# A change to a kernel

A Trainium2 kernel in raw Bass. Each change is traced through the code before it is run; then its result is given, and at the end why.

## The inputs

From the reference program:

~~~python
kernel_name = 'mk_gnn_ffn_d1_gnn_r32_b3fc09'
~~~

The reference program's inputs, by name, type and shape:

~~~text
x: float32 [10000, 768]
src: int32 [10000]
dst: int32 [10000]
L0_gnn_W_fc: float32 [64, 64]
L0_gnn_attn_l: float32 [12, 64]
L0_gnn_attn_r: float32 [12, 64]
L0_gnn_W_res: float32 [64, 64]
L0_ffn_slots: float32 [64, 768]
L0_ffn_scale: float32 [64]
L0_ffn_fc1_weight: float32 [64, 768, 96]
L0_ffn_fc1_bias: float32 [64, 96]
L0_ffn_fc2_weight: float32 [64, 96, 768]
L0_ffn_fc2_bias: float32 [64, 768]
L0_ffn_norm_weight: float32 [768]
~~~

## The kernel

This version passes the check below. Parts that the changes do not touch are left out, as marked.

~~~python
import concourse.bass as bass
from concourse import mybir
from concourse.alu_op_type import AluOpType as ALU
from contextlib import ExitStack
F32 = mybir.dt.float32
BF16 = mybir.dt.bfloat16
I32 = mybir.dt.int32
ACT = mybir.ActivationFunctionType
AX = mybir.AxisListType
P = 128
LAP = 6
# ... lines 12 to 19 stand in the diff
    def ring(self, depth):
        return self.slot % depth
    def div(self, depth):
        return self.lap * (LAP // depth) + self.slot // depth
    def after(self, depth):
        return not isinstance(self.t, int) or self.t >= depth
    def shift(self, by):
        over = (self.slot + by) // LAP
        return Step(self.t + by, self.lap + over, (self.slot + by) % LAP, P)
def ring_uses(tiles, depth, slot):
    return (tiles - slot + depth - 1) // depth
def walk(eng, full, unroll, tail_rows, body):
    for t in range(unroll):
        body(Step(t, 0, t, P))
    with eng.Fori(1, full // unroll) as lap:
        for k in range(unroll):
            body(Step(lap * unroll + k, lap, k, P))
    if tail_rows:
        body(Step(full, full // unroll, 0, tail_rows))
def build(nc, x, src, dst, w_cat, w_fc, attn, slots, scale, w1, b1t, w2, b2, norm_w, out):
    N, D = x.shape
    H, DH = attn.shape[1] // 2, w_fc.shape[0]
    S, _, F = w1.shape
    FULL, TAIL = N // P, N % P
    NT = FULL + 1
    C = D // P
    ET = 80
    EG = 4
    GROUPS = ET // EG
# ... lines 49 to 58 stand in the diff
    x1_dram = nc.dram_tensor("x1_dram", (N, D), F32).ap()
    ctx = ExitStack()
    with ctx:
        def sb(name, shape, dt=F32):
            return ctx.enter_context(nc.sbuf_tensor(name, shape, dt))
# ... lines 64 to 71 stand in the diff
        logits = sb("logits", [P, NT, S])
        src_i = sb("src_i", [P, ET], I32)
        dst_i = sb("dst_i", [P, ET], I32)
# ... lines 75 to 86 left out
        def scratch(name, shape, dt=F32):
            return ph.enter_context(nc.sbuf_tensor(name, shape, dt))
# ... lines 89 to 98 left out
        dst_ti = scratch("dst_ti", [P, ET], I32)
        hi_i = scratch("hi_i", [P, ET], I32)
# ... lines 101 to 106 stand in the diff
        scale_sb = scratch("scale_sb", [S, 1])
        s_norm = scratch("s_norm", [S, 4])
        xa = scratch("xa", [P, 6, D])
        ha = scratch("ha", [P, 2, D])
        haT = scratch("haT", [P, 2, D])
# ... lines 112 to 115 left out
        XR = 2 * EG
# ... lines 117 to 123 stand in the diff
        lk = scratch("lk", [P, EG, H])
# ... lines 125 to 127 left out
        smax = scratch("smax", [EG * H, P])
# ... lines 129 to 139 stand in the diff
        zo = scratch("zo", [P, 4, ROW])
# ... lines 141 to 144 left out
        rr = scratch("rr", [ET, ROW])
        ff = scratch("ff", [ET, ROW])
# ... lines 147 to 149 left out
        bwT = scratch("bwT", [ET, H, ET])
# ... lines 151 to 156 left out
        ph = ExitStack()
# ... lines 158 to 165 stand in the diff
        uT = scratch("uT", [P, D])
# ... lines 167 to 200 left out
        ps = ctx.enter_context(nc.psum_tensor("ps", [P, 8 * 512], F32))
        def bank(b, n=512, at=0):
            return ps[:, b * 512 + at:b * 512 + at + n]
        def sems(names):
            return [sem(n) for n in names.split()]
        s_in, s_edge_in, s_edge_pad, s_dstp, s_ident, s_pool = sems("s_in s_edge_in s_edge_pad s_dstp s_ident s_pool")
# ... lines 207 to 229 stand in the diff
            "g_init g_lt g_max g_new g_neg g_exp g_c g_cd g_back g_pg g_y g_l g_ym g_ya")
        f_in, f_d, f_p, f_a, f_h, f_y = sems("f_in f_d f_p f_a f_h f_y")
        f_w1 = [sem(f"f_w1_{i}") for i in range(4)]
        f_w2 = [sem(f"f_w2_{i}") for i in range(4)]
# ... lines 234 to 239 stand in the diff
            n = [start]
            def link(ins):
                n[0] += 1
                ins.then_inc(s, 1)
                eng.wait_ge(s, n[0])
# ... lines 245 to 247 left out
        def _(sp):
            sp.wait_ge(s_edge_pad, 2)
# ... lines 250 to 252 left out
                             lst[E_FULL * P:].rearrange("(a p) -> a p", a=1)).then_inc(s_edge_in, 16)
# ... lines 254 to 260 stand in the diff
            sp.wait_ge(s_edge_in, 64)
            sp.dma_start(dst_padded[:, :], e_dst[:, :]).then_inc(s_dstp, 16)
            def load_x(st):
# ... lines 264 to 270 stand in the diff
                sp.dma_start(dst_row[:, gb, :],
                             dst_padded[bass.ds(lap * 2 * EG + gb * EG, EG), :]
                             .rearrange("k p -> (k p)").partition_broadcast(P)).then_inc(e_row[gb], 16)
            def rows_out(lap, k):
                t = lap * XR + k
# ... lines 276 to 278 left out
                sp.dma_start(seg_rows[bass.ds(t * P, P), :], zo[:, k % 4, :]).then_inc(e_out[k % 4], 16)
# ... lines 280 to 323 left out
            def store_out(st):
                sp.wait_ge(o_o, st.t + 1)
                sp.dma_start(out[tile_rows(st), :], oo[0:st.rows, st.ring(3), :]).then_inc(o_out[st.ring(3)], 16)
            walk(sp, FULL, NU, TAIL, store_out)
            for i in range(3):
                sp.wait_ge(o_out[i], 16 * ring_uses(NT, 3, i))
        @block.gpsimd
# ... lines 331 to 336 stand in the diff
            g.memset(ones[:, :], 1.0).then_inc(s_pool, 1)
# ... lines 338 to 340 left out
            g.memset(table[:, :, :], 0.0).then_inc(s_pool, 1)
# ... lines 342 to 351 left out
            def rstd(st):
                b = st.ring(2)
                g.wait_ge(a_mv, st.t + 1)
                g.tensor_tensor(mva[:, b, 2:3], mva[:, b, 1:2], kc[:, 1:2], ALU.add).then_inc(a_ve, 1)
                g.wait_ge(a_ve, st.t + 1)
                g.tensor_tensor(mva[:, b, 3:4], mva[:, b, 2:3], kc[:, 0:1], ALU.pow).then_inc(a_rstd, 1)
# ... lines 358 to 401 stand in the diff
                                 in_offset=bass.IndirectOffsetOnAxis(ap=first_end[:, 0:1], axis=0)).then_inc(b_ff, 16)
            g.wait_ge(b_dve, 22)
            g.wait_ge(b_in, 16)
            g.indirect_dma_start(out=seg_rows[:, :], in_=ff[:, :], in_offset=None,
                                 out_offset=bass.IndirectOffsetOnAxis(ap=first_end[:, 0:1], axis=0)).then_inc(b_fix, 16)
            g.wait_ge(b_fix, 16)
# ... lines 408 to 423 stand in the diff
                u, r, s6 = st.t, st.ring(3), st.slot
                base = u * 6
                g.wait_ge(n_mv, u + 1)
                g.tensor_tensor(pw[:, 0:1], mvn[:, r, 1:2], kc[:, 2:3], ALU.mult).then_inc(n_pw, 1)
                g.wait_ge(n_pw, base + 1)
                g.tensor_tensor(pw[:, 1:2], pw[:, 0:1], kc[:, 3:4], ALU.add).then_inc(n_pw, 1)
# ... lines 430 to 457 left out
            for i in range(3):
                g.wait_ge(n_st[i], 16 * ring_uses(NT, 3, i))
            def load_x1(st):
# ... lines 461 to 463 left out
                g.dma_start(xo[0:st.rows, st.slot, :], x1_dram[tile_rows(st), :]).then_inc(o_x[st.slot], 16)
            walk(g, FULL, NU, TAIL, load_x1)
# ... lines 466 to 472 stand in the diff
            for i, m in enumerate((e_srcf, e_dstf, e_flag)):
                last = tr(bank(7, ET, i * ET), m[:, :], ident[0:ET, 0:ET])
            last.then_inc(s_pe, 1)
            pe.wait_ge(s_dve, 6)
# ... lines 477 to 479 left out
            pe.wait_ge(s_dve, 16)
# ... lines 481 to 495 stand in the diff
                pe.wait_ge(a_hh, st.t + 1)
                if st.after(2):
                    pe.wait_ge(a_ev, st.t - 1)
                for c in range(C):
                    last = tr(bank(2 * b, P, c * P), ha[:, b, c * P:(c + 1) * P], ident[:, :])
                last.then_inc(a_tr, 1)
# ... lines 502 to 506 left out
            def group(lap, gb, first):
# ... lines 508 to 520 left out
                for j in range(EG):
                    last = mm(ps[0:ET, 6 * 512:6 * 512 + P], hot_hi[:, gb, j, :], hot_lo[:, gb, j, :],
# ... lines 523 to 554 left out
            HH = H // 2
            for i in range(2):
                last = mm(ps[0:ET, i * 512:i * 512 + HH * ET], ones[0:ET, 0:ET],
                          bd[:, i * HH:(i + 1) * HH, :].rearrange("j h k -> j (h k)"), start=True, stop=True)
            last.then_inc(b_pe, 1)
            pe.wait_ge(b_act, 1)
            for h in range(H):
                at = (2 + h // HH) * 512 + (h % HH) * ET
                last = tr(ps[0:ET, at:at + ET], be[:, h, :], ident[0:ET, 0:ET])
# ... lines 564 to 579 stand in the diff
                if st.after(1):
                    pe.wait_ge(n_L, st.t)
                for c in range(C):
                    last = mm(bank(5, S), uT[:, c * P:(c + 1) * P], slT[:, c, :], start=(c == 0), stop=(c == C - 1))
                last.then_inc(n_lg, 1)
            def group_transpose(q, tiles, rows, first):
# ... lines 586 to 590 left out
                for j in range(tiles):
                    last = tr(ps[0:S, 6 * 512 + j * P:6 * 512 + j * P + rows], lg[0:rows, j, :],
# ... lines 593 to 602 left out
            def group_inputs(q, tiles, rows, s0, first):
# ... lines 604 to 606 left out
                for c in range(C):
                    for j in range(tiles):
                        last = mm(bank(7, S, c * S), uu[0:rows, s0 + j, c:D:C], pg[0:rows, j, :],
                                  start=(j == 0), stop=(j == tiles - 1))
                last.then_inc(g_y, 1)
# ... lines 612 to 635 stand in the diff
                last.then_inc(n_t3, 1)
                if k == 0 and st.after(3):
                    group_transpose(st.div(3) - 1, NG, P, isinstance(st.t, int) and st.t < 6)
# ... lines 639 to 645 stand in the diff
            group_back(QL - 1, NG, P)
            group_inputs(QL - 1, NG, P, NG, False)
            group_transpose(QL, 1, TAIL, False)
# ... lines 649 to 651 left out
            mm(bank(5, S), ones[0:S, :], cdiag[:, :], start=True, stop=True).then_inc(f_p, 1)
            pe.wait_ge(f_d, 3)
            def first_products(lap):
                for q in range(4):
                    pe.wait_ge(f_w1[q], 16 * (lap + 1))
                    for e in range(2):
                        s = lap * 8 + 2 * q + e
                        for c in range(C):
                            last = mm(ps[0:F, bass.ds(s, 1)], w1b[:, q, e, c * F:(c + 1) * F],
                                      yT[:, c, bass.ds(s, 1)], start=(c == 0), stop=(c == C - 1))
                    last.then_inc(f_h, 1)
            def second_products(lap):
                for q in range(4):
                    pe.wait_ge(f_w2[q], 16 * (lap + 1))
                    for e in range(2):
                        s = lap * 8 + 2 * q + e
                        for c in range(C):
                            last = mm(ps[:, bass.ds(512 + c * S + s, 1)], w2b[:, q, e, c * P:(c + 1) * P],
# ... lines 670 to 679 left out
            for c in range(C):
                last = tr(ps[0:S, 2 * 512 + c * P:2 * 512 + (c + 1) * P], y2T[:, c * S:(c + 1) * S], ident[:, :])
# ... lines 682 to 689 left out
            def out_step(st):
# ... lines 691 to 695 left out
                tr(ps[0:S, (4 + b) * 512:(4 + b) * 512 + P], ex[:, b, :], ident[:, :]).then_inc(o_t, 1)
# ... lines 697 to 699 left out
            walk(pe, FULL, NU, TAIL, out_step)
            mix(Step(FULL, FULL // NU, 0, P))
        @block.scalar
# ... lines 703 to 714 stand in the diff
                if st.after(2):
# ... lines 716 to 722 stand in the diff
                    table_out(st.t - 1 - NU, NU, P)
            act.wait_ge(s_pool, POOL_SET)
# ... lines 725 to 731 stand in the diff
            table_out(FULL, 1, TAIL)
            def group(lap, gb, first):
# ... lines 734 to 737 left out
                copy(flagT[:, 0:P], ps[0:EG * H, 4 * 512 + P:4 * 512 + 2 * P]).then_inc(e_flag_ev, 1)
# ... lines 739 to 743 left out
                for j in range(EG):
# ... lines 745 to 747 left out
                    copy(zo[:, j, D + H:ROW], eem[:, gb, 1, j, :]).then_inc(e_mcp, 1)
# ... lines 749 to 753 left out
            act.wait_ge(b_dve, 12)
# ... lines 755 to 765 stand in the diff
                act.wait_ge(g_neg, q + 1)
                if not first:
# ... lines 768 to 770 left out
                nc.scalar.activation(dT[:, 0:cols], ps[0:S, 6 * 512:6 * 512 + cols], ACT.Exp, bias=nneg[:, :],
                                     accum_out=dsum[:, :]).then_inc(g_exp, 1)
                nc.scalar.activation(cc[:, :], mrun[:, 1 - par, :], ACT.Exp, bias=nneg[:, :]).then_inc(g_c, 1)
# ... lines 774 to 780 stand in the diff
                nc.scalar.activation(usq[:, :], uu[:, st.slot, :], ACT.Square, accum_out=usum[:, r, :]).then_inc(n_sq, 1)
# ... lines 782 to 785 left out
                copy(uT[:, :], bank(0, D)).then_inc(n_ev3, 1)
                if st.after(1):
                    keep(st.shift(-1))
# ... lines 789 to 795 stand in the diff
            QL = FULL // NG
            group_exp(QL - 1, (QL - 1) % 2, NG * P, False)
            group_exp(QL, QL % 2, TAIL, False)
# ... lines 799 to 821 left out
        def _(dve):
            v = nc.vector
# ... lines 824 to 830 stand in the diff
            dve.wait_ge(s_copies, 2)
            link(v.tensor_scalar(e_flag[:, 1:P], e_eq[:, 1:P], -BIG, None, ALU.mult))
            dve.wait_ge(s_ident, 2)
            dve.wait_ge(s_pe, 2)
            v.tensor_copy(src_i[:, :], bank(7, ET)).then_inc(s_copies, 1)
            v.tensor_copy(flag_t[:, :], bank(7, ET, 2 * ET)).then_inc(s_copies, 1)
            v.tensor_scalar(dst_i[:, :], bank(7, ET, ET), float(N - 1), None, ALU.min).then_inc(s_copies, 1)
            v.tensor_copy(dst_ti[:, :], bank(7, ET, ET)).then_inc(s_copies, 1)
# ... lines 839 to 857 left out
            link(v.tensor_tensor(chain[:, :], chain[:, :], e_eq[:, 0:ET], ALU.mult))
            link(v.tensor_scalar(chain[:, :], chain[:, :], -1.0, BIG, ALU.add, ALU.mult))
            for half in range(2):
# ... lines 861 to 870 stand in the diff
            link(v.tensor_copy(slT[:, :, :].rearrange("p c s -> p (c s)"), bank(7, C * S)))
            def normalise(st):
                b = st.ring(2)
                dve.wait_ge(a_rstd, st.t + 1)
                if st.after(2):
                    dve.wait_ge(a_tr, st.t - 1)
                v.tensor_scalar(ha[:, b, :], xa[:, st.slot, :], mva[:, b, 0:1], mva[:, b, 3:4], ALU.subtract, ALU.mult)\
                    .then_inc(a_hh, 1)
                v.tensor_copy(table[:, bass.ds(st.t, 1), MEAN:RSTD + 1], mva[:, b, 0:4:3]).then_inc(a_mr, 1)
            def stats_step(st):
# ... lines 881 to 883 left out
                v.bn_stats(bna[:, b, 6:12], xa[:, st.slot, 512:D]).then_inc(a_bn, 1)
                dve.wait_ge(a_bn, st.t + 1)
                if st.after(2):
                    dve.wait_ge(a_mr, st.t - 1)
                if st.after(1):
                    normalise(st.shift(-1))
                v.bn_aggr(mva[:, b, 0:2], bna[:, b, :]).then_inc(a_mv, 1)
            walk(dve, FULL, NU, TAIL, stats_step)
            normalise(Step(FULL, FULL // NU, 0, P))
            dve.wait_ge(a_tab, NT)
            v.memset(flagT[:, P:P + 1], 0.0).then_inc(e_init, 1)
            v.memset(deg[:, :], 0.0).then_inc(e_init, 1)
            dve.wait_ge(e_init, 2)
# ... lines 897 to 904 stand in the diff
                                iota_f[:, :].unsqueeze(1).broadcast_to([P, EG, P]), ALU.is_equal)
                v.tensor_tensor(hot_hi[:, gb, :, :], hi_f[:, bass.ds(t0, EG)].unsqueeze(2).broadcast_to([P, EG, ET]),
                                iota_f[:, 0:ET].unsqueeze(1).broadcast_to([P, EG, ET]), ALU.is_equal).then_inc(e_hot, 1)
                dve.wait_ge(e_sc, n + 1)
                v.scalar_tensor_tensor(lk[:, :, :], sc[:, :, :], SLOPE, sc[:, :, :], ALU.mult, ALU.max).then_inc(e_lk, 1)
# ... lines 910 to 917 left out
                v.tensor_tensor_scan(smax[:, ::-1], flagT[:, P:0:-1], pmax[:, ::-1], -BIG,
                                     ALU.add, ALU.max).then_inc(e_sm, 1)
                dve.wait_ge(e_hist, n + 1)
                v.tensor_tensor(deg[:, :], deg[:, :], ps[0:ET, 6 * 512:6 * 512 + P], ALU.add).then_inc(e_deg, 1)
                dve.wait_ge(e_sm, n + 1)
                v.tensor_tensor(dif[:, :], ps[0:EG * H, 4 * 512:4 * 512 + P], smax[:, :], ALU.subtract).then_inc(e_dif, 1)
                if not early:
# ... lines 925 to 948 stand in the diff
                    v.reciprocal(rl[:, b, :], bank(2 * b + 1, H, D - 512)).then_inc(e_rl, 1)
                    if not first:
# ... lines 951 to 957 stand in the diff
                rows(1)
                sums(0)
                rows(2)
# ... lines 961 to 984 left out
            HH = H // 2
# ... lines 986 to 1003 left out
            link(v.tensor_tensor(bcf[:, :], bcf[:, :], ff[:, LC:LC + H], ALU.mult))
            dve.wait_ge(b_pe, 5)
# ... lines 1006 to 1012 stand in the diff
                                 btot[:, :].unsqueeze(2).broadcast_to([ET, H, DH]), ALU.mult))
            link(v.tensor_tensor(fz, fz, bzv, ALU.add))
# ... lines 1015 to 1019 left out
            def hh(st):
                r = st.ring(3)
                dve.wait_ge(n_x[r], 16 * st.div(3) + 16)
# ... lines 1023 to 1036 stand in the diff
                dve.wait_ge(n_tok, st.t + 1)
                if st.after(3):
                    dve.wait_ge(g_lt, st.div(3))
                    dve.wait_ge(n_keep, st.t - 2)
                v.tensor_scalar(lg[:, r, :], bank(5, S), tok[:, r, :], None, ALU.mult).then_inc(n_L, 1)
# ... lines 1042 to 1061 left out
            def group_sum(q):
# ... lines 1063 to 1066 left out
                v.tensor_tensor(yT[:, :, :].rearrange("p c s -> p (c s)"), ytmp[:, :, :].rearrange("p c s -> p (c s)"),
                                bank(7, C * S), ALU.add).then_inc(g_ya, 1)
            def node_step(st):
                r, k = st.ring(3), st.slot % NG
                tail = isinstance(st.t, int) and st.t == FULL
                if not tail:
                    hh(st.shift(1))
# ... lines 1074 to 1080 stand in the diff
                dve.wait_ge(n_bn, st.t + 1)
                if st.after(1):
                    logits_of(st.shift(-1))
                v.bn_aggr(mvn[:, r, :], bnn[:, :]).then_inc(n_mv, 1)
                if k == 2 and st.after(5):
                    group_scale(st.div(3) - 1, isinstance(st.t, int) and st.t < 6)
                if st.after(6):
                    dve.wait_ge(g_y, st.div(3) - 1)
# ... lines 1089 to 1096 stand in the diff
                    group_max(st.div(3) - 1, (st.slot // NG + 1) % 2, NG * P)
# ... lines 1098 to 1104 stand in the diff
            group_max(QL - 1, (QL - 1) % 2, NG * P)
            group_scale(QL - 1, False)
# ... lines 1107 to 1168 left out
~~~

## The check

Each version is built for the chip and then run in the instruction-level simulator with its race detector on. The run must end, and the outputs must be finite and agree with the reference within bounds. A version can fail by a data race, a semaphore race, a deadlock, NaN or inf, wrong values, a read of memory that it has not written, or a refusal by the build. The simulator fills memory that was never written with NaN and refuses most reads of bytes that still belong to an earlier tile. The race detector takes semaphore waits and drains, with what follows from them, as order. Queue order serves between TensorE's matmuls and transposes, except in the row-tile case below; on another engine it does not order a compute instruction's write after an earlier compute instruction's read, whatever the distance. It also counts as data races, when nothing orders them, two engines on one PSUM bank and 32-partition quadrant, reads included; two matmuls from different row tiles of one tiling mode into one bank and quadrant; and two Pool instructions in which different Q7 cores both read or both write the same 16 partitions, the cores being counted from each operand's start partition. A wait on an engine's compute instruction covers its earlier compute instructions. Most reads of SBUF or PSUM bytes last written under another tensor's name are refused, padding included.

## Change 1, to the kernel above

~~~diff
--- before.py
+++ after.py
@@ -12,8 +12,8 @@
 BIG = 1.0e38
 EPS = 1e-5
 SLOPE = 0.2
-TAB = 32
-A2, MEAN, RSTD = 12, 24, 25
+TAB = 16
+MEAN, RSTD = 12, 13
 class Step:
     def __init__(self, t, lap, slot, rows):
         self.t, self.lap, self.slot, self.rows = t, lap, slot, rows
@@ -49,10 +49,14 @@
     PAD_NODE = ET * P - 1
     ROW = D + 2 * H
     NU = LAP
+    FC = 2 * DH + 4
+    A1C, A2C = 2 * DH, 2 * DH + 2
+    WIDE = C * FC
     POOL_SET = 10
     NG = 3
     LAPS_E = ET // (2 * EG)
     E_FULL, E_TAIL = src.shape[0] // P, src.shape[0] % P
+    node_rows = nc.dram_tensor("node_rows", (N, WIDE), F32).ap()
     node_table = nc.dram_tensor("node_table", (N, TAB), F32).ap()
     seg_rows = nc.dram_tensor("seg_rows", (ET * P, ROW), F32).ap()
     dst_padded = nc.dram_tensor("dst_padded", (ET, P), I32).ap()
@@ -64,8 +68,8 @@
         def sem(name):
             return ctx.enter_context(nc.semaphore(name))
         ident = sb("ident", [P, P])
-        wcat = sb("wcat", [P, DH])
-        avec = sb("avec", [P, C * 2 * H])
+        wres = sb("wres", [P, P])
+        wfc = sb("wfc", [P, C, FC])
         slT = sb("slT", [P, C, S])
         wn = sb("wn", [P, D])
         table = sb("table", [P, NT + 1, TAB])
@@ -101,6 +105,8 @@
         lo_i = scratch("lo_i", [P, ET], I32)
         iota_i = scratch("iota_i", [P, P], I32)
         wfc2 = scratch("wfc2", [DH, 2 * DH])
+        wfcT = scratch("wfcT", [P, DH])
+        frow = scratch("frow", [P, 3, WIDE])
         attn_sb = scratch("attn_sb", [DH, 2 * H])
         slots_sb = scratch("slots_sb", [S, D])
         slots_sq = scratch("slots_sq", [S, D])
@@ -117,7 +123,6 @@
         dst_row = scratch("dst_row", [P, 2, EG * P], I32)
         ix_s = scratch("ix_s", [P, 2, EG], I32)
         ix_d = scratch("ix_d", [P, 2, EG], I32)
-        tg_s = scratch("tg_s", [P, 2, EG, TAB])
         tg_d = scratch("tg_d", [P, 2, EG, TAB])
         dsc = scratch("dsc", [P, 2, EG])
         sc = scratch("sc", [P, EG, H])
@@ -129,11 +134,10 @@
         dif = scratch("dif", [EG * H, P])
         eeT = scratch("eeT", [EG * H, P])
         eem = scratch("eem", [P, 2, 2, EG, H])
-        wt = scratch("wt", [P, 2, EG, H])
         hot_hi = scratch("hot_hi", [P, 2, EG, ET], BF16)
         hot_lo = scratch("hot_lo", [P, 2, EG, P], BF16)
         deg = scratch("deg", [ET, P])
-        xg = scratch("xg", [P, XR, D])
+        xg = scratch("xg", [P, XR, WIDE])
         vv = scratch("vv", [P, 2, D])
         same = scratch("same", [P, 2, P])
         rl = scratch("rl", [P, 2, H])
@@ -158,8 +162,10 @@
         xn = scratch("xn", [P, 3, D])
         ixn = scratch("ixn", [P, 3, 1], I32)
         mr = scratch("mr", [P, 3, 2])
-        cat = scratch("cat", [P, 3, D + ROW])
-        catT = scratch("catT", [P, H * P])
+        hn = scratch("hn", [P, 3, D])
+        hnT = scratch("hnT", [P, D])
+        agg = scratch("agg", [P, 3, ROW])
+        gat = scratch("gat", [P, D])
         x1 = scratch("x1", [P, 3, D])
         uu = scratch("uu", [P, NU, D])
         usq = scratch("usq", [P, D])
@@ -207,23 +213,24 @@
         s_dve, s_pe, s_gp = sems("s_dve s_pe s_gp")
         s_copies, s_sq, s_slots = sems("s_copies s_sq s_slots")
         xa_in = [sem(f"xa_in_{i}") for i in range(6)]
-        a_bn, a_mv, a_ve, a_rstd, a_hh, a_mr, a_tr, a_ev, a_att, a_tab, a_out = sems(
-            "a_bn a_mv a_ve a_rstd a_hh a_mr a_tr a_ev a_att a_tab a_out")
+        a_bn, a_mv, a_ve, a_rstd, a_hh, a_mr, a_tr, a_ev, a_att, a_row, a_tab, a_out = sems(
+            "a_bn a_mv a_ve a_rstd a_hh a_mr a_tr a_ev a_att a_row a_tab a_out")
+        a_st = [sem(f"a_st_{i}") for i in range(3)]
         e_row = [sem(f"e_row_{i}") for i in range(2)]
         e_tab = [sem(f"e_tab_{i}") for i in range(2)]
         e_x = [sem(f"e_x_{i}") for i in range(XR)]
         e_out = [sem(f"e_out_{i}") for i in range(4)]
         e_ix, e_sc, e_lk, e_fb, e_dsc, e_tr, e_flag_ev, e_pm, e_sm, e_dif = sems(
             "e_ix e_sc e_lk e_fb e_dsc e_tr e_flag_ev e_pm e_sm e_dif")
-        e_exp, e_back, e_em, e_wt, e_hot, e_hist, e_deg, e_init = sems(
-            "e_exp e_back e_em e_wt e_hot e_hist e_deg e_init")
+        e_exp, e_back, e_em, e_hot, e_hist, e_deg, e_init = sems(
+            "e_exp e_back e_em e_hot e_hist e_deg e_init")
         e_vv, e_same, e_mm, e_rl, e_z, e_lcp, e_mcp, e_go = sems("e_vv e_same e_mm e_rl e_z e_lcp e_mcp e_go")
         b_in, b_ff, b_fix, b_dve, b_pe, b_act = sems("b_in b_ff b_fix b_dve b_pe b_act")
         n_x = [sem(f"n_x_{i}") for i in range(3)]
         n_ag = [sem(f"n_ag_{i}") for i in range(3)]
         n_st = [sem(f"n_st_{i}") for i in range(3)]
-        n_ix, n_mr, n_hh, n_t1, n_ev01, n_ev2, n_mm, n_x1, n_bn, n_mv, n_u, n_sq = sems(
-            "n_ix n_mr n_hh n_t1 n_ev01 n_ev2 n_mm n_x1 n_bn n_mv n_u n_sq")
+        n_ix, n_mr, n_hh, n_t1, n_ev1, n_mm, n_sum, n_x1, n_bn, n_mv, n_u, n_sq = sems(
+            "n_ix n_mr n_hh n_t1 n_ev1 n_mm n_sum n_x1 n_bn n_mv n_u n_sq")
         n_t3, n_ev3, n_lg, n_pw, n_gam, n_tok, n_L, n_keep, n_go = sems(
             "n_t3 n_ev3 n_lg n_pw n_gam n_tok n_L n_keep n_go")
         g_init, g_lt, g_max, g_new, g_neg, g_exp, g_c, g_cd, g_back, g_pg, g_y, g_l, g_ym, g_ya = sems(
@@ -234,6 +241,7 @@
         o_x = [sem(f"o_x_{i}") for i in range(6)]
         o_out = [sem(f"o_out_{i}") for i in range(3)]
         o_cw, o_cexp, o_ex, o_t, o_ev, o_mm, o_o = sems("o_cw o_cexp o_ex o_t o_ev o_mm o_o")
+        IN_DMAS = 16 * 10
         def tile_rows(st):
             return bass.ds(st.t * P, st.rows)
         def chain_of(eng, s, start=0):
@@ -254,7 +262,13 @@
             sp.dma_start(wfc2[:, 0:DH], w_fc[:, :]).then_inc(s_in, 16)
             sp.dma_start(wfc2[:, DH:2 * DH], w_fc[:, :]).then_inc(s_in, 16)
             sp.dma_start(attn_sb[:, :], attn[:, :]).then_inc(s_in, 16)
-            sp.dma_start(wcat[:, :], w_cat[:, :]).then_inc(s_in, 16)
+            for half in range(2):
+                rows = slice(half * DH, (half + 1) * DH)
+                sp.dma_start(wfcT[rows, :], w_cat[DH:2 * DH, :]).then_inc(s_in, 16)
+            sp.wait_ge(s_edge_pad, 3)
+            for half in range(2):
+                rows = slice(half * DH, (half + 1) * DH)
+                sp.dma_start(wres[rows, rows], w_cat[0:DH, :]).then_inc(s_in, 16)
             sp.dma_start(slots_sb[:, :], slots[:, :]).then_inc(s_in, 16)
             sp.dma_start(scale_sb[:, :], scale.rearrange("(s a) -> s a", a=1)).then_inc(s_in, 16)
             sp.dma_start(wn[:, :], norm_w.partition_broadcast(P)).then_inc(s_in, 16)
@@ -264,7 +278,16 @@
                 if st.after(6):
                     sp.wait_ge(a_hh, st.t - 5)
                 sp.dma_start(xa[0:st.rows, st.slot, :], x[tile_rows(st), :]).then_inc(xa_in[st.slot], 16)
-            walk(sp, FULL, NU, TAIL, load_x)
+            def store_row(st):
+                sp.wait_ge(a_row, st.t + 1)
+                sp.dma_start(node_rows[tile_rows(st), :], frow[0:st.rows, st.ring(3), :]).then_inc(a_st[st.ring(3)], 16)
+            def stats_io(st):
+                load_x(st)
+                if st.after(3):
+                    store_row(st.shift(-3))
+            walk(sp, FULL, NU, TAIL, stats_io)
+            for t in range(NT - 3, NT):
+                store_row(Step(t, t // NU, t % NU, P if t < FULL else TAIL))
             sp.wait_ge(s_dstp, 16)
             sp.wait_ge(a_tab, NT)
             def row_in(lap, gb):
@@ -331,6 +354,7 @@
         def _(g):
             g.memset(e_src[:, :], 0).then_inc(s_edge_pad, 1)
             g.memset(e_dst[:, :], PAD_NODE).then_inc(s_edge_pad, 1)
+            g.memset(wres[:, :], 0.0).then_inc(s_edge_pad, 1)
             g.memset(ident[:, :], 0.0).then_inc(s_ident, 1)
             for i, v in enumerate((-0.5, EPS, 1.0 + EPS, EPS * EPS)):
                 g.memset(kc[:, i:i + 1], v).then_inc(s_pool, 1)
@@ -358,44 +382,41 @@
             walk(g, FULL, NU, TAIL, rstd)
             g.wait_ge(a_tab, NT)
             g.wait_ge(a_out, 16 * (FULL // NU + 1))
-            def table_rows(lap, gb, first):
+            for i in range(3):
+                g.wait_ge(a_st[i], 16 * ring_uses(NT, 3, i))
+            def group_rows(lap, gb, first):
                 if not first:
                     for j in range(EG):
                         g.wait_ge(e_x[gb * EG + j], lap * 16)
-                    g.wait_ge(e_tab[gb], lap * 32 * EG)
+                    g.wait_ge(e_tab[gb], lap * 16 * EG)
                     g.sem_inc(e_go, 1)
                 base = lap * XR + gb * EG
                 g.tensor_copy(ix_s[:, gb, :], src_i[:, bass.ds(base, EG)]).then_inc(e_ix, 1)
                 g.tensor_copy(ix_d[:, gb, :], dst_i[:, bass.ds(base, EG)]).then_inc(e_ix, 1)
                 g.wait_ge(e_ix, (lap * 2 + gb) * 2 + 2)
                 if not first:
-                    g.wait_ge(e_wt, lap * 2 + gb - 1)
-                    g.wait_ge(e_vv, (lap * 2 + gb - 1) * EG)
+                    g.wait_ge(e_sc, lap * 2 + gb - 1)
                 g.sem_inc(e_go, 1)
                 for j in range(EG):
-                    for ix, tg in ((ix_s, tg_s), (ix_d, tg_d)):
-                        g.indirect_dma_start(
-                            out=tg[:, gb, j, :], out_offset=None, in_=node_table[:, :],
-                            in_offset=bass.IndirectOffsetOnAxis(ap=ix[:, gb, j:j + 1], axis=0))\
-                            .then_inc(e_tab[gb], 16)
-            def x_rows(lap, gb, first):
+                    g.indirect_dma_start(
+                        out=tg_d[:, gb, j, :], out_offset=None, in_=node_table[:, :],
+                        in_offset=bass.IndirectOffsetOnAxis(ap=ix_d[:, gb, j:j + 1], axis=0))\
+                        .then_inc(e_tab[gb], 16)
                 for j in range(EG):
                     slot = gb * EG + j
                     if not first:
                         g.wait_ge(e_vv, (lap - 1) * XR + slot + 1)
                         g.sem_inc(e_go, 1)
                     g.indirect_dma_start(
-                        out=xg[:, slot, :], out_offset=None, in_=x[:, :],
+                        out=xg[:, slot, :], out_offset=None, in_=node_rows[:, :],
                         in_offset=bass.IndirectOffsetOnAxis(ap=ix_s[:, gb, j:j + 1], axis=0))\
                         .then_inc(e_x[slot], 16)
             g.wait_ge(s_dve, 16)
             for gb in range(2):
-                table_rows(0, gb, True)
-                x_rows(0, gb, True)
+                group_rows(0, gb, True)
             with g.Fori(1, LAPS_E) as lap:
                 for gb in range(2):
-                    table_rows(lap, gb, False)
-                    x_rows(lap, gb, False)
+                    group_rows(lap, gb, False)
             for j in range(4):
                 g.wait_ge(e_out[j], 16 * (ET // 4))
             g.indirect_dma_start(out=ff[:, :], out_offset=None, in_=seg_rows[:, :],
@@ -408,16 +429,16 @@
             def gather(st, first):
                 r, u = st.ring(3), st.t
                 if not first:
-                    g.wait_ge(n_t1, u - 2)
+                    g.wait_ge(n_sum, u - 2)
                     g.wait_ge(n_hh, u - 2)
                     g.wait_ge(n_ag[r], 16 * st.div(3))
                     g.sem_inc(n_go, 1)
                 g.tensor_copy(ixn[:, r, :], pos_i[:, bass.ds(u, 1)]).then_inc(n_ix, 1)
                 g.tensor_copy(mr[:, r, :], table[:, bass.ds(u, 1), MEAN:RSTD + 1]).then_inc(n_mr, 1)
-                g.memset(cat[:, r, D:D + ROW], 0.0).then_inc(n_ix, 1)
+                g.memset(agg[:, r, :], 0.0).then_inc(n_ix, 1)
                 g.wait_ge(n_ix, u * 2 + 2)
                 g.sem_inc(n_go, 1)
-                g.indirect_dma_start(out=cat[:, r, D:D + ROW], out_offset=None, in_=seg_rows[:, :],
+                g.indirect_dma_start(out=agg[:, r, :], out_offset=None, in_=seg_rows[:, :],
                                      in_offset=bass.IndirectOffsetOnAxis(ap=ixn[:, r, :], axis=0),
                                      bounds_check=ET * P - 1, oob_is_err=False).then_inc(n_ag[r], 16)
             def norms(st):
@@ -466,7 +487,7 @@
         @block.tensor
         def _(pe):
             mm, tr = nc.tensor.matmul, nc.tensor.transpose
-            pe.wait_ge(s_in, 16 * 7)
+            pe.wait_ge(s_in, IN_DMAS)
             mm(bank(6, 2 * H), wfc2[:, :], attn_sb[:, :], start=True, stop=True).then_inc(s_pe, 1)
             pe.wait_ge(s_ident, 2)
             pe.wait_ge(s_dve, 4)
@@ -481,15 +502,16 @@
             for c in range(C):
                 last = tr(bank(7, S, c * S), slots_sq[:, c * P:(c + 1) * P], ident[0:S, 0:S])
             last.then_inc(s_pe, 1)
-            pe.wait_ge(s_dve, 21)
+            pe.wait_ge(s_dve, 23)
             def attention(st):
                 b = st.ring(2)
                 pe.wait_ge(a_ev, st.t + 1)
                 if st.after(2):
+                    pe.wait_ge(a_row, st.t - 1)
                     pe.wait_ge(a_tab, st.t - 1)
                 for c in range(C):
-                    last = mm(bank(4 + b, 2 * H), haT[:, b, c * P:(c + 1) * P], avec[:, c * 2 * H:(c + 1) * 2 * H],
-                              start=(c == 0), stop=(c == C - 1))
+                    last = mm(bank(4 + 2 * b + c // 3, FC, c % 3 * FC), haT[:, b, c * P:(c + 1) * P], wfc[:, c, :],
+                              start=True, stop=True)
                 last.then_inc(a_att, 1)
             def stats_step(st):
                 b = st.ring(2)
@@ -564,16 +586,14 @@
             last.then_inc(b_pe, 1)
             pe.wait_ge(b_dve, 15)
             for h in range(H):
-                mm(ps[0:ET, 4 * 512 + h * DH:4 * 512 + (h + 1) * DH], bwT[:, h, :], rr[:, h:D:H],
+                mm(ps[0:ET, 4 * 512 + h * DH:4 * 512 + (h + 1) * DH], bwT[:, h, :], rr[:, h * DH:(h + 1) * DH],
                    start=True, stop=True)
                 last = mm(ps[0:ET, 6 * 512 + h:6 * 512 + h + 1], bwT[:, h, :], ones[0:ET, 0:1], start=True, stop=True)
             last.then_inc(b_pe, 1)
-            def cat_transposes(st):
-                r = st.ring(3)
-                pe.wait_ge(n_ag[r], 16 * st.div(3) + 16)
+            def x_transposes(st):
                 pe.wait_ge(n_hh, st.t + 1)
-                for h in range(H):
-                    last = tr(bank(0, P, h * P), cat[:, r, h:2 * D:H], ident[:, :])
+                for c in range(C):
+                    last = tr(bank(0, P, c * P), hn[:, st.ring(3), c * P:(c + 1) * P], ident[:, :])
                 last.then_inc(n_t1, 1)
             def slot_logits(st):
                 pe.wait_ge(n_ev3, st.t + 1)
@@ -612,24 +632,23 @@
             def node_mm(st):
                 k = st.slot % NG
                 tail = isinstance(st.t, int) and st.t == FULL
-                pe.wait_ge(n_ev01, st.t + 1)
-                pe.wait_ge(n_ev2, st.t + 1)
+                pe.wait_ge(n_ev1, st.t + 1)
                 if st.after(1):
-                    pe.wait_ge(n_x1, st.t)
-                for h in range(H):
-                    last = mm(bank(3, DH, h * DH), catT[:, h * P:(h + 1) * P], wcat[:, :], start=True, stop=True)
+                    pe.wait_ge(n_sum, st.t)
+                for c in range(C):
+                    last = mm(bank(3, P, c * P), hnT[:, c * P:(c + 1) * P], wres[:, :], start=True, stop=True)
                 last.then_inc(n_mm, 1)
                 if st.after(1):
                     slot_logits(st.shift(-1))
                 if not tail:
                     if st.after(1):
                         pe.wait_ge(n_ev3, st.t)
-                    cat_transposes(st.shift(1))
+                    x_transposes(st.shift(1))
                 if k == 2 and st.after(5):
                     q = st.div(3) - 1
                     group_back(q, NG, P)
                 if not tail:
-                    pe.wait_ge(n_ev01, st.t + 2)
+                    pe.wait_ge(n_ev1, st.t + 2)
                 pe.wait_ge(n_u, st.t + 1)
                 for c in range(C):
                     last = tr(bank(0, P, c * P), uu[:, st.slot, c * P:(c + 1) * P], ident[:, :])
@@ -639,7 +658,7 @@
                 if k == 2 and st.after(5):
                     group_inputs(st.div(3) - 1, NG, P, (st.slot + 1) % NU, isinstance(st.t, int) and st.t < 6)
             pe.wait_ge(b_fix, 16)
-            cat_transposes(Step(0, 0, 0, P))
+            x_transposes(Step(0, 0, 0, P))
             walk(pe, FULL, NU, TAIL, node_mm)
             slot_logits(Step(FULL, FULL // NU, 0, P))
             QL = FULL // NG
@@ -703,12 +722,20 @@
         def _(act):
             def copy(o, i):
                 return nc.scalar.activation(o, i, ACT.Copy)
-            act.wait_ge(s_in, 16 * 7)
+            act.wait_ge(s_in, IN_DMAS)
             nc.scalar.activation(slots_sq[:, :], slots_sb[:, :], ACT.Square, accum_out=s_norm[:, 0:1]).then_inc(s_sq, 1)
             def table_out(t0, k, rows):
                 act.dma_start(node_table[bass.ds(t0 * P, (k - 1) * P + rows), :]
                               .rearrange("(k p) c -> p k c", k=k),
                               table[0:rows, bass.ds(t0, k), :]).then_inc(a_out, 16)
+            def rows_of(st):
+                b, f = st.ring(2), st.ring(3)
+                out2 = ps[:, (4 + 2 * b) * 512:(6 + 2 * b) * 512].rearrange("p (k n) -> p k n", n=512)[:, :, 0:3 * FC]
+                if st.after(3):
+                    act.wait_ge(a_st[f], 16 * st.div(3))
+                copy(frow[:, f, :].rearrange("p (k n) -> p k n", k=2), out2).then_inc(a_row, 1)
+                copy(table[:, bass.ds(st.t, 1), 0:H].rearrange("p t (k c i) -> p (t k) c i", k=2, i=2),
+                     out2.rearrange("p k (c f) -> p k c f", f=FC)[:, :, :, A2C:FC]).then_inc(a_tab, 1)
             def stats_step(st):
                 b = st.ring(2)
                 act.wait_ge(a_tr, st.t + 1)
@@ -716,7 +743,7 @@
                     act.wait_ge(a_att, st.t - 1)
                 copy(haT[:, b, :], bank(2 * b, D)).then_inc(a_ev, 1)
                 if st.after(2):
-                    copy(table[:, bass.ds(st.t - 2, 1), 0:2 * H], bank(4 + b, 2 * H)).then_inc(a_tab, 1)
+                    rows_of(st.shift(-2))
                 if st.slot == 1 and st.after(NU):
                     act.wait_ge(a_tab, st.t - 1)
                     act.wait_ge(a_mr, st.t - 1)
@@ -725,7 +752,7 @@
             walk(act, FULL, NU, TAIL, stats_step)
             for t in (FULL - 1, FULL):
                 act.wait_ge(a_att, t + 1)
-                copy(table[:, t, 0:2 * H], bank(4 + t % 2, 2 * H)).then_inc(a_tab, 1)
+                rows_of(Step(t, t // NU, t % NU, P))
             act.wait_ge(a_tab, NT)
             act.wait_ge(a_mr, NT)
             table_out(FULL - NU, NU, P)
@@ -755,11 +782,11 @@
             nc.scalar.activation(be[:, :, :], bm[:, :, :], ACT.Exp).then_inc(b_act, 1)
             act.wait_ge(b_dve, 13)
             nc.scalar.activation(bcf[:, :], bdf[:, :], ACT.Exp).then_inc(b_act, 1)
-            def ev01(st):
+            def ev1(st):
                 act.wait_ge(n_t1, st.t + 1)
                 if st.after(1):
                     act.wait_ge(n_mm, st.t)
-                copy(catT[:, 0:1024], bank(0, 1024)).then_inc(n_ev01, 1)
+                copy(hnT[:, :], bank(0, D)).then_inc(n_ev1, 1)
             def keep(st):
                 copy(logits[:, bass.ds(st.t, 1), :], lg[:, st.ring(3), :]).then_inc(n_keep, 1)
             def group_exp(q, par, cols, first):
@@ -774,7 +801,7 @@
             def node_step(st):
                 r = st.ring(3)
                 if not (isinstance(st.t, int) and st.t == FULL):
-                    ev01(st.shift(1))
+                    ev1(st.shift(1))
                 act.wait_ge(n_u, st.t + 1)
                 if st.after(3):
                     act.wait_ge(n_tok, st.t - 2)
@@ -789,7 +816,7 @@
                 if st.slot % NG == 1 and st.after(4):
                     group_exp(st.div(3) - 1, (st.slot // NG + 1) % 2, NG * P, isinstance(st.t, int) and st.t < 6)
             act.wait_ge(b_fix, 16)
-            ev01(Step(0, 0, 0, P))
+            ev1(Step(0, 0, 0, P))
             walk(act, FULL, NU, TAIL, node_step)
             act.wait_ge(n_L, NT)
             keep(Step(FULL, FULL // NU, 0, P))
@@ -824,7 +851,7 @@
             link = chain_of(dve, s_dve)
             dve.wait_ge(s_edge_in, 64)
             v.memset(e_flag[:, 0:1], 0.0).then_inc(s_copies, 1)
-            v.memset(avec[:, :], 0.0).then_inc(s_copies, 1)
+            v.memset(wfc[:, :, :], 0.0).then_inc(s_copies, 1)
             link(v.tensor_copy(e_srcf[:, :], e_src[:, :]))
             link(v.tensor_copy(e_dstf[:, :], e_dst[:, :]))
             link(v.tensor_tensor(e_eq[:, 1:P], e_dstf[:, 1:P], e_dstf[:, 0:P - 1], ALU.not_equal))
@@ -861,10 +888,13 @@
                 for part in range(2):
                     at = half + part * H
                     link(v.tensor_copy(
-                        avec[half * DH:(half + 1) * DH, at:at + (2 * H + 2) * (C - 1) + 1:2 * H + 2],
-                        ps[half * DH:(half + 1) * DH, 6 * 512 + at:6 * 512 + part * H + H:2]))
+                        wfc[half * DH:(half + 1) * DH, :, A1C + 2 * part + half:A1C + 2 * part + half + 1],
+                        ps[half * DH:(half + 1) * DH, 6 * 512 + at:6 * 512 + part * H + H:2].unsqueeze(2)))
+            dve.wait_ge(s_in, IN_DMAS)
+            for half in range(2):
+                rows = slice(half * DH, (half + 1) * DH)
+                link(v.tensor_copy(wfc[rows, :, rows], wfcT[rows, :].unsqueeze(1).broadcast_to([DH, C, DH])))
             dve.wait_ge(s_gp, 2)
-            dve.wait_ge(s_in, 16 * 7)
             v.tensor_scalar(slots_sq[:, :], slots_sb[:, :], s_norm[:, 2:3], scale_sb[:, :], ALU.mult, ALU.mult)\
                 .then_inc(s_slots, 1)
             dve.wait_ge(s_pe, 4)
@@ -897,8 +927,13 @@
             def group(lap, gb, first, early):
                 n = lap * 2 + gb
                 t0 = lap * XR + gb * EG
-                dve.wait_ge(e_tab[gb], 32 * EG * (lap + 1))
-                v.tensor_tensor(sc[:, :, :], tg_s[:, gb, :, 0:H], tg_d[:, gb, :, A2:A2 + H], ALU.add).then_inc(e_sc, 1)
+                dve.wait_ge(e_tab[gb], 16 * EG * (lap + 1))
+                for j in range(EG):
+                    dve.wait_ge(e_x[gb * EG + j], 16 * (lap + 1))
+                v.tensor_tensor(sc[:, :, :].rearrange("p k (c i) -> p k c i", i=2),
+                                xg[:, gb * EG:(gb + 1) * EG, :]
+                                .rearrange("p k (c f) -> p k c f", f=FC)[:, :, :, A1C:A1C + 2],
+                                tg_d[:, gb, :, 0:H].rearrange("p k (c i) -> p k c i", i=2), ALU.add).then_inc(e_sc, 1)
                 if not early:
                     dve.wait_ge(e_hist, n - 1)
                 v.tensor_tensor(hot_lo[:, gb, :, :], lo_f[:, bass.ds(t0, EG)].unsqueeze(2).broadcast_to([P, EG, P]),
@@ -925,24 +960,21 @@
                     dve.wait_ge(e_mcp, (n - 1) * EG)
                 dve.wait_ge(e_back, n + 1)
                 v.tensor_copy(eem[:, gb, :, :, :].rearrange("p a k h -> p (a k h)"), bank(5, 2 * EG * H)).then_inc(e_em, 1)
-                dve.wait_ge(e_em, n + 1)
-                v.tensor_tensor(wt[:, gb, :, :], eem[:, gb, 0, :, :],
-                                tg_s[:, gb, :, RSTD:RSTD + 1].broadcast_to([P, EG, H]), ALU.mult).then_inc(e_wt, 1)
                 dve.wait_ge(e_row[gb], 16 * (lap + 1))
                 dve.wait_ge(e_dsc, n + 1)
-                dve.wait_ge(e_wt, n + 1)
+                dve.wait_ge(e_em, n + 1)
                 def rows(j):
                     t, b = t0 + j, j % 2
                     if not first or j >= 2:
                         dve.wait_ge(e_mm, t - 1)
                     v.tensor_scalar(same[:, b, :], dst_row[:, gb, j * P:(j + 1) * P], dsc[:, gb, j:j + 1], None,
                                     ALU.is_equal).then_inc(e_same, 1)
-                    dve.wait_ge(e_x[gb * EG + j], 16 * (lap + 1))
-                    v.scalar_tensor_tensor(
-                        vv[:, b, :].rearrange("p (h d) -> p h d", d=DH),
-                        xg[:, gb * EG + j, :].rearrange("p (h d) -> p h d", d=DH), tg_s[:, gb, j, MEAN:MEAN + 1],
-                        wt[:, gb, j, :].unsqueeze(2).broadcast_to([P, H, DH]), ALU.subtract, ALU.mult)\
-                        .then_inc(e_vv, 1)
+                    v.tensor_tensor(
+                        vv[:, b, :].rearrange("p (c i d) -> p c i d", c=C, d=DH),
+                        xg[:, gb * EG + j, :].rearrange("p (c f) -> p c f", f=FC)[:, :, 0:2 * DH]
+                        .rearrange("p c (i d) -> p c i d", i=2),
+                        eem[:, gb, 0, j, :].rearrange("p (c i) -> p c i", i=2).unsqueeze(3)
+                        .broadcast_to([P, C, 2, DH]), ALU.mult).then_inc(e_vv, 1)
                 def sums(j):
                     t, b = t0 + j, j % 2
                     dve.wait_ge(e_mm, t + 1)
@@ -951,7 +983,7 @@
                         dve.wait_ge(e_out[j], 16 * n)
                     v.tensor_copy(zo[:, j, D:D + H], bank(2 * b + 1, H, D - 512)).then_inc(e_lcp, 1)
                     dve.wait_ge(e_rl, t + 1)
-                    v.tensor_tensor(zo[:, j, 0:D].rearrange("p (d h) -> p h d", h=H),
+                    v.tensor_tensor(zo[:, j, 0:D].rearrange("p (h d) -> p h d", h=H),
                                     bank(2 * b, D).rearrange("p (h d) -> p h d", d=DH),
                                     rl[:, b, :].unsqueeze(2).broadcast_to([P, H, DH]), ALU.mult).then_inc(e_z, 1)
                 rows(0)
@@ -1006,7 +1038,7 @@
             link(v.tensor_tensor(btot[:, :], bcf[:, :], ps[0:ET, 6 * 512:6 * 512 + H], ALU.add))
             link(v.reciprocal(btot[:, :], btot[:, :]))
             link(v.tensor_tensor(bcf[:, :], bcf[:, :], btot[:, :], ALU.mult))
-            fz = ff[:, 0:D].rearrange("k (d h) -> k h d", h=H)
+            fz = ff[:, 0:D].rearrange("k (h d) -> k h d", h=H)
             bzv = bz[:, :].rearrange("k (h d) -> k h d", d=DH)
             link(v.tensor_tensor(fz, fz, bcf[:, :].unsqueeze(2).broadcast_to([ET, H, DH]), ALU.mult))
             link(v.tensor_tensor(bzv, ps[0:ET, 4 * 512:4 * 512 + D].rearrange("k (h d) -> k h d", d=DH),
@@ -1023,14 +1055,8 @@
                 dve.wait_ge(n_mr, st.t + 1)
                 if st.after(3):
                     dve.wait_ge(n_t1, st.t - 2)
-                v.tensor_scalar(cat[:, r, 0:D].rearrange("p (d h) -> p h d", h=H),
-                                xn[:, r, :].rearrange("p (h d) -> p h d", d=DH), mr[:, r, 0:1], mr[:, r, 1:2],
+                v.tensor_scalar(hn[:, r, :], xn[:, r, :], mr[:, r, 0:1], mr[:, r, 1:2],
                                 ALU.subtract, ALU.mult).then_inc(n_hh, 1)
-            def ev2(st):
-                dve.wait_ge(n_t1, st.t + 1)
-                if st.after(1):
-                    dve.wait_ge(n_mm, st.t)
-                v.tensor_copy(catT[:, 1024:H * P], bank(2)).then_inc(n_ev2, 1)
             def logits_of(st):
                 r = st.ring(3)
                 dve.wait_ge(n_lg, st.t + 1)
@@ -1074,7 +1100,10 @@
                 dve.wait_ge(n_mm, st.t + 1)
                 if st.after(3):
                     dve.wait_ge(n_st[r], 16 * st.div(3))
-                v.scalar_tensor_tensor(x1[:, r, :], bank(3, D), 0.0, xn[:, r, :], ALU.max, ALU.add).then_inc(n_x1, 1)
+                dve.wait_ge(n_ag[r], 16 * st.div(3) + 16)
+                v.tensor_tensor(gat[:, :], bank(3, D), agg[:, r, 0:D], ALU.add).then_inc(n_sum, 1)
+                dve.wait_ge(n_sum, st.t + 1)
+                v.scalar_tensor_tensor(x1[:, r, :], gat[:, :], 0.0, xn[:, r, :], ALU.max, ALU.add).then_inc(n_x1, 1)
                 dve.wait_ge(n_x1, st.t + 1)
                 v.bn_stats(bnn[:, 0:6], x1[:, r, 0:512])
                 v.bn_stats(bnn[:, 6:12], x1[:, r, 512:D]).then_inc(n_bn, 1)
@@ -1089,8 +1118,6 @@
                 dve.wait_ge(n_mv, st.t + 1)
                 v.scalar_tensor_tensor(uu[:, st.slot, :], x1[:, r, :], mvn[:, r, 0:1], wn[:, :],
                                        ALU.subtract, ALU.mult).then_inc(n_u, 1)
-                if not tail:
-                    ev2(st.shift(1))
                 if k == 0 and st.after(6):
                     group_sum(st.div(3) - 2)
                 if k == 1 and st.after(4):
@@ -1098,7 +1125,6 @@
                 if k == 2 and st.after(5):
                     group_weights(st.div(3) - 1, NG, P, (st.slot + 1) % NU)
             hh(Step(0, 0, 0, P))
-            ev2(Step(0, 0, 0, P))
             walk(dve, FULL, NU, TAIL, node_step)
             logits_of(Step(FULL, FULL // NU, 0, P))
             QL = FULL // NG
~~~

### Trace

1. The hunks, in order.
- Constants: `TAB` 32→16, `A2` gone, `MEAN, RSTD` = 12, 13. New `FC`, `A1C`, `A2C`, `WIDE`, and DRAM `node_rows`.
- SBUF: `wres`, `wfc`, `wfcT`, `frow` come; `wcat`, `avec`, `tg_s`, `wt` go; `xg` widens. In the node phase `hn`, `hnT`, `agg`, `gat` replace `cat`, `catT`.
- Semaphores: `a_row`, `a_st[3]`, `n_ev1`, `n_sum` come; `e_wt`, `n_ev01`, `n_ev2` go; `IN_DMAS` = 160.
- SP: new weight loads and `store_row`. Pool: `wres` memset, `group_rows`, `agg` gather.
- PE: attention writes banks 4 to 7; the node product uses `wres`. ACT: `rows_of`, `ev1`.
- DVE: `wfc` build, new `sc`, `vv`, `zo` layout, `gat`.

2. Sizes. The old `A2=12` gives H=12, and `D=H*DH`. `attn_sb` and the half layout with P=128 give DH=64, D=768, C=6. So FC=132, WIDE=792, ROW=792, A1C=128, A2C=130. Node phase: removed 3·1560·4+1536·4 = 24,864 B; added 9216+3072+9504+3072 = 24,864 B. The edge phase grows by about 6 KiB with `frow`, offset partly by `table`; its full total cannot be formed from the printed lines.

3. Input count. The old loads are `wfc2` twice, `attn_sb`, `wcat`, `slots_sb`, `scale_sb`, `wn`: 7. The new ones are 2+1+2+2+3 = 10, matching `IN_DMAS = 16 * 10`. PE, ACT and DVE all wait for 160. `wres` is zeroed by Pool as the third `s_edge_pad` increment, and SP waits for 3 before the two diagonal blocks land. The earlier wait for 2 is met by the first two Pool memsets in order.

4. `wfc`. The DVE memset is the second early `s_copies` increment and `dve.wait_ge(s_copies, 2)` follows it. The attention copies write `[64, 6, 1]` at column 128+2·part+half, reading columns half+12·part in steps of 2, six of them. Chunk c, half i is head 2c+i, so the column is right. Two further links fill the diagonal blocks after the wait for 160. The link count rises by 2, as does PE's wait 21→23. Does 23 include the `slT` read of bank 7, now overwritten by attention at b=1? The middle links are partly left out; four links from the half loop and one for `slT` after a count of 16 give the old 21, which fits Pool's and PE's waits for 16. So 23 plausibly covers `slT`, and each link also covers earlier DVE reads of banks 6 and 7.

5. Attention banks. Tile 0 uses banks 4 and 5, tile 1 uses 6 and 7, each with 3·132 = 396 columns. Every matmul has `start=True`; nothing accumulates, and the Trainium skill's PSUM page says `first_mm` clears bits, not data, so neighbours survive. The transposes use banks 0 to 3. Tile 2 waits for `a_row` ≥ 1 and `a_tab` ≥ 1, so ACT has finished tile 0's banks.

6. `rows_of`. At ACT step t=5, `a_att` ≥ 4 covers attention of tile 3; `rows_of(3)` waits `a_st[0]` ≥ 16·1, which is tile 0's store. The `frow` copy is `[P,2,396]` on both sides. The table copy is `[P,2,3,2]` on both sides: (k c i) gives head 2(3k+c)+i. The destination merges `(t k)` with t of size 1, stride 16 against 12; this merge is describable only because t has one element, and how the builder's rearrange treats it is not shown. DVE's MEAN and RSTD bytes at 12 and 13 are disjoint from 0 to 11.

7. Could the stores deadlock? SP at t loads x(t), then waits `a_row` ≥ t−2, that is `rows_of(t-3)` in ACT step t−1. That step needs the transpose of t−1, which needs `normalise(t-1)`, run in DVE's step t after x(t) arrives. x(t) was issued just before the wait. `load_x` waits `a_hh` ≥ t−5, older still. PE's attention(t) waits `rows_of(t-2)`, issued right after the `a_ev` it also needs. No cycle. The last three stores cover NT−3 to NT−1, the tail with `TAIL` rows, and Pool waits `16 * ring_uses(NT, 3, i)` on each before gathering.

8. Edge gathers. Each group adds 4·16 to `e_tab[gb]`; DVE waits `16 * EG * (lap + 1)` = 64 at lap 0, and each `e_x` ≥ 16. Reuse at lap 1, gb 0: `e_tab[0]` ≥ 64 and `e_x` ≥ 16 protect the index tiles; `e_sc` ≥ 1 protects `tg_d`; `e_vv` ≥ slot+1 protects `xg[slot]`. `sc` also reads `xg`, but earlier on DVE than that `vv`, so the same wait covers it. Group n needs only `e_vv` of group n−2, so no cycle arises.

9. `sc` has three free dims `[4,6,2]` on every operand. `vv` has `[6,2,64]`, with the weight broadcast along d. Removing `wt` makes `vv` the reader of `eem`; is the rewrite of `eem[gb]` two groups later ordered? `sums` waits `e_mm` ≥ t+1, and PE waits `e_vv` ≥ t+1 before that matmul, so its completion follows the `vv` instruction. That closes the DVE write after read. Data arrives through `e_em`.

10. Edge PSUM. Is hist's bank 6 free of ACT's last reads (tile FULL−1 uses 6 and 7 when odd)? The histogram needs `hot_hi` from DVE, which passed `dve.wait_ge(a_tab, NT)`. The group's transposes in omitted lines cannot be checked directly; bank 4, already read by ACT before, had the same need.

11. Layout and mathematics. The old product stacked h and the aggregate for `w_cat`. Now rows 0:64 act through `wres` and rows 64:128 through `wfc` before aggregation, which is linear. `zo`, `fz` and `rr[:, h*DH:(h+1)*DH]` are all changed to (h d), matching bank 3's chunk order. `gat` adds them before the relu and the `xn` residual. Mean and rstd are already applied in `ha`.

12. Node phase. Step t: PE waits `n_ev1` ≥ t+1 and `n_sum` ≥ t before banks 3 and 4. ACT's `ev1` waits `n_mm` before rewriting `hnT`. `hn` reuse waits `n_t1` ≥ t−2. `agg` reuse at u waits `n_sum` ≥ u−2, the sum of u−3. DVE waits `n_ag[r]` before reading it. Is `gat` rewritten while `x1` of the previous tile reads it? The previous step executed `dve.wait_ge(n_x1, st.t + 1)`, so no. The moved gather wait asks only for a sum three tiles back, which needs no later gather. Removing `ev2` removes bank 2 and both its waits.

13. Weighing. No race, wrong index or cycle appears in the printed lines. The riskiest new accesses are attention's writes to banks 6 and 7, closed at the start by `pe.wait_ge(s_dve, 23)` and in steady state by `pe.wait_ge(a_row, st.t - 1)` with its `a_tab` partner. What remains is the `(t k)` merge, the unseen edge lines and the uncounted space. The forecast is that the version passes.

Verdict before the run: it passes the check (chance of passing: 77 in 100).

### Result

The version failed with a data race.

~~~text
RaceCondition: Single-core race (core 0)
WRITE(deg) without proper synchronization with prior op READ(frow) that updates a_st_1 to 416, but this WRITE only waited on a_st_1 >= 400. The prior op is SDMA packets on HWDGE queue of SP (qSPDynamicHW) engines 0,1,2,3,4,5,6,7,8,9,10,11,12,13,14,15 (#170 on engine 0).
Prior Instruction I-206 :  SP DMACopy wait:S[a_row]>=77 out=[dt.float32@node_rows_set+7704576:[[792, 128], [1, 792]]] in=[dt.float32@frow_set+792:[[2376, 128], [1, 792]]] queue=qSPDynamicHW mode=Copy oob_is_err=True cce_op=AluOpType.bypass single_packet=False ant_dge_precooked=True  update:S[a_st_1]+=16
Current Instruction I-4768 : DVE Memset out=[dt.float32@deg_set:[[128, 80], [1, 128]]] mode=Const constant=0  update:S[e_init]++1
~~~

## Trying a fix

The SP store I-206 still reads `frow` while DVE's memset I-4768 writes `deg`, which evidently reuses those bytes. Offset 7704576 / (128·792) is tile 76, ring 1. `a_st[1]` reaches 416 after 26 stores, tiles 1 to 76. DVE's wait for `a_tab` covers only ACT's copies. Through them it inherits `rows_of(76)`'s wait, 16·25 = 400, hence tile 73's store. The change added `frow` and its asynchronous store, but only Pool waits for all stores before the edge phase. Step 7 checked that wait for the gathers, not for reused scratch. A repair must finish all three rings before any edge-phase scratch write. DVE needs this before `flagT` and `deg`, SP before `dst_row`; ACT's left-out opening writes are likely exposed too, so all three wait.

~~~diff
--- before.py
+++ after.py
@@ -243,4 +243,7 @@
         o_cw, o_cexp, o_ex, o_t, o_ev, o_mm, o_o = sems("o_cw o_cexp o_ex o_t o_ev o_mm o_o")
         IN_DMAS = 16 * 10
+        def rows_stored(eng):
+            for i in range(3):
+                eng.wait_ge(a_st[i], 16 * ring_uses(NT, 3, i))
         def tile_rows(st):
             return bass.ds(st.t * P, st.rows)
@@ -289,4 +292,5 @@
             for t in range(NT - 3, NT):
                 store_row(Step(t, t // NU, t % NU, P if t < FULL else TAIL))
+            rows_stored(sp)
             sp.wait_ge(s_dstp, 16)
             sp.wait_ge(a_tab, NT)
@@ -758,4 +762,5 @@
             table_out(FULL - NU, NU, P)
             table_out(FULL, 1, TAIL)
+            rows_stored(act)
             def group(lap, gb, first):
                 n = lap * 2 + gb
@@ -922,4 +927,5 @@
             normalise(Step(FULL, FULL // NU, 0, P))
             dve.wait_ge(a_tab, NT)
+            rows_stored(dve)
             v.memset(flagT[:, P:P + 1], 0.0).then_inc(e_init, 1)
             v.memset(deg[:, :], 0.0).then_inc(e_init, 1)
~~~

Each engine now sees the final count of every `a_st` ring before its edge-phase writes; ring 1 therefore includes the missing 416. ACT has issued every `rows_of` and SP every store before waiting, so no cycle arises, and no later increment touches these semaphores. No space is added. The remaining risk is a second fault hidden behind this early one, in the edge or node phase, where several lines are left out. Chance of passing: 77 in 100.

The patched version passed the check.

The run confirms that the waits remove the reported race (the patched version was not run on a chip). The SP and ACT hunks were not tested alone: no printed line places `dst_row` or `flagT` on `frow`'s bytes, and ACT's rests on left-out lines, so both hunks are perhaps excess order. "A repair must finish all three rings before any edge-phase scratch write" is too wide: only a write to bytes that a store may still be reading needs the order, and the message shows that for ring 1 and DVE's write of `deg` alone.

## Why change 1 failed

The deciding rule combines the message with the Trainium skill's DMA page: the full completion increment shows that a DMA has finished with its data. An engine's increment after filling a buffer says nothing of a DMA that then reads it. The earlier kernel had neither `frow` nor `store_row`, so the phase gate on `a_tab` sufficed there. A chip can be harmed: the memset may zero rows still being stored to `node_rows` (not run).

The trace in hindsight. Step 7 stopped short. It closed the last stores with Pool's wait on `a_st`, which guards the gathers of `node_rows` in DRAM and Pool's own later writes. It never asked who next writes the SBUF bytes of `frow`.

Step 2 had already misplaced the buffer: "The edge phase grows by about 6 KiB with `frow`". `frow` is declared beside `xa`, `ha` and `haT`, the buffers of the statistics phase.

Printed code pointed at the reuse. DVE holds the memsets of `flagT` and `deg` behind `dve.wait_ge(a_tab, NT)`, although neither uses the table. SP has the same gate before `row_in`. Such gates serve as phase boundaries, and the diff added a DMA reader that they do not cover. The patched version adds waits at both gates and on ACT; the message shows only DVE's to have been missing.

Step 10 quoted that same DVE wait and used it only for PSUM bank 6. Step 13 then ranked the PSUM writes as riskiest, and its finding that no race appears is false.

To carry over. When a change adds a DMA that reads a scratch buffer of one phase, check that every engine making a first write to those bytes in the next phase is ordered after that DMA's final completion count, not only after the instruction that filled the buffer.
